# A change to a kernel

A Trainium2 kernel in raw Bass. Each change is traced through the code before it is run; then its result is given, and at the end why.

## The inputs

From the reference program:

~~~python
kernel_name = 'mk_decoder_preln_d1_seqx_r8_1f55f2'
~~~

The reference program's inputs, by name, type and shape:

~~~text
x: float32 [4, 256, 256]
ctx_512: float32 [4, 1601, 64]
L0_attn_wq: float32 [2048, 256]
L0_attn_wk: float32 [512, 256]
L0_attn_wv: float32 [512, 256]
L0_attn_wo: float32 [256, 2048]
L0_xattn_Wq: float32 [256, 256]
L0_xattn_Wkv_expand: float32 [512, 64]
L0_xattn_Wout: float32 [256, 256]
L0_ffn_w_gate: float32 [256, 1024]
L0_ffn_w_up: float32 [256, 1024]
L0_ffn_w_down: float32 [1024, 256]
~~~

## The kernel

This version passes the check below. Parts that the changes do not touch are left out, as marked.

~~~python
from contextlib import ExitStack
import numpy as np
import concourse.bass as bass
from concourse import mybir
ALU = mybir.AluOpType
ACT = mybir.ActivationFunctionType
AX = mybir.AxisListType
F32 = mybir.dt.float32
F32R = mybir.dt.float32r
BF16 = mybir.dt.bfloat16
P = 128
B, S, D = 4, 256, 256
KT = D // P
TT = S // P
H, KV, HD = 32, 8, 64
R = H // KV
HALF = HD // 2
WIN = 32
QB = 32
NQB = S // QB
WK = QB + WIN
PAIRS = KV // 2
GROUPS = KV // 4
QG = GROUPS * R
RG = QG + GROUPS
XH, XD, L = 16, 16, 64
HG = XH * XD // P
HPT = P // XD
XU0, XU1 = 4, 8
XU = XU0 + XU1
WCHUNKS = 8
LATE = 4
WARM = 9
SWAPPED = {2: 2, 4: 3, 6: 2}
UNITS = NQB + XU
FF = 1024
FC = FF // (4 * P)
EPS = 1e-5
MASKED = -1.0e37
LAG_T, LAG_V = 3, 4
V_BLOCKS = 16 * 2 * 2 * (P // QB)
ND = 4
NPT = 4
HEAD = 3
X_FILL = {1: 0, 3: 1, 5: 2, 7: 3, 9: 4, 12: 5}
OUT0_AT = 10
BANK_S, BANK_PT, BANK_O, BANKS_M = 0, 2, 4, (6, 7, 5)
NM = 3
NF = 3
NEXT_USES = [("ln1", 0), ("k0", 1), ("k1", 2), ("q0", 0), ("q1", 1), ("q2", 2), ("q3", 0), ("v0", 1), ("q4", 2), ("v1", 0),
             ("q5", 1), ("q6", 2), ("q7", 0), ("xk", 1), ("xv", 2)]
USES = [("wo0", 0), ("ln1", 1), ("v0", 1), ("wo1", 0), ("ln20", 2), ("xq0", 1), ("v1", 2), ("k0", 1), ("ln21", 0),
        ("k1", 2), ("xq1", 0), ("q0", 1), ("q1", 2), ("q2", 0), ("q3", 1), ("q4", 2), ("out0", 0), ("q5", 1), ("out1", 0),
        ("q6", 2), ("q7", 1), ("ln3", 0), ("xk", 2), ("xv", 1), ("down", 0)]
FFN_USES = [f"{w}{c}{j}" for c in range(FC) for j in range(2) for w in ("gate", "up")]
ORDER = [(u, None, k) for u, k in NEXT_USES]
ORDER += [(u, b, k) for b in range(B) for u, k in USES if b + 1 < B or u not in dict(NEXT_USES)]
PLACE = {(u, b): (k, sum(o[2] == k for o in ORDER[:n])) for n, (u, b, k) in enumerate(ORDER)}
FFN_ORDER = [(u, b) for b in range(B) for u in FFN_USES]
def ring_use(name, b):
    if name in FFN_USES:
        n = FFN_ORDER.index((name, b))
        return NM + n % NF, n // NF
    return PLACE[name, b]
def cross_heads(j):
    if j < XU0:
        return [HPT * (j // 2) + j % 2 + 2 * k for k in range(4)]
    j -= XU0
    return [HPT * (j // 4) + 4 * (j % 2) + j // 2 % 2 + 2 * k for k in range(2)]
def build(nc, x, ctxT, wqk, wv, wo, xwq, xwk, xwv, xwo, wgu, wd, trig, masks, ident, rowmask, out):
    es = ExitStack()
    with es:
        def sb(name, shape, dt=F32):
            return es.enter_context(nc.sbuf_tensor(name, shape, dt))
        def sem(name):
            return es.enter_context(nc.semaphore(name))
# ... lines 77 to 81 left out
        xwv_sb = sb("xwv_sb", [L, D])
# ... lines 83 to 111 left out
        v_sb = sb("v_sb", [P, TT, KV * HD])
        vb = sb("vb", [P, P // QB, TT, PAIRS, HD])
        prob = sb("prob", [P, ND, 512])
        mask_f = prob[:, 0, 0:2 * WK + P]
        warm = prob[:, 1, 0:P]
# ... lines 117 to 120 left out
        ctx_sb = sb("ctx_sb", [L, S])
# ... lines 122 to 124 left out
        with nc.sbuf_tensor("work", [P, 16, S], F32) as work:
            pass
        q4 = sb("q4", [P, 2 * TT, HPT // 2, HG, P], F32R)
        k4 = sb("k4", [P, HPT // 2, 2, HG, S], F32R)
# ... lines 129 to 134 left out
        ps = es.enter_context(nc.psum_tensor("ps", [P, 8, 512], F32))
# ... lines 136 to 141 left out
        s_wk = sem("s_wk")
        s_wq = [sem(f"s_wq{k}") for k in range(QG // 2)]
        s_wv = sem("s_wv")
        s_wrest = [sem(f"s_w{n}") for n in ("wo", "xattn", "d")]
# ... lines 146 to 149 left out
        s_xres = sem("s_xres")
        s_ctx = sem("s_ctx")
        s_zero = sem("s_zero")
        s_cbf = sem("s_cbf")
        s_filled = [sem(f"s_filled{k}") for k in range(NM + NF)]
        s_drained = [sem(f"s_drained{k}") for k in range(NM + NF)]
        s_stats = sem("s_stats")
        s_mom = sem("s_mom")
        s_power = sem("s_power")
        s_var = sem("s_var")
        s_rstd = sem("s_rstd")
        s_xn = sem("s_xn")
        s_sums = sem("s_sums")
        s_kd = sem("s_kd")
        s_vb = sem("s_vb")
        s_x3hi = sem("s_x3hi")
        s_wraw = [sem(f"s_wraw{k}") for k in range(WCHUNKS // 2)]
        s_whi = sem("s_whi")
        s_wlo = sem("s_wlo")
        s_score = sem("s_score")
        s_max = sem("s_max")
        s_sub = sem("s_sub")
        s_exp = sem("s_exp")
        s_sum = sem("s_sum")
        s_inv = sem("s_inv")
        s_norm = sem("s_norm")
        s_tr = sem("s_tr")
# ... lines 177 to 192 left out
        kx = nc.dram_tensor("kx", (2, P, HG * S), F32, kind="Internal").ap()
        qx = nc.dram_tensor("qx", (2, TT, P, HG * P), F32, kind="Internal").ap()
        def bank(name, b):
            k, _ = ring_use(name, b)
            return ps[:, BANKS_M[k] if k < NM else BANK_PT + k - NM, :]
        def half_banks(name, b):
            return bank(name, b).rearrange("p (t n) -> p t n", t=2)
        def quarter_banks(name, b):
            return bank(name, b).rearrange("p (t n) -> p t n", t=4)
        def wait_filled(eng, name, b):
            k, n = ring_use(name, b)
            eng.wait_ge(s_filled[k], n + 1)
        def wait_drained(eng, name, b):
            k, n = ring_use(name, b)
            eng.wait_ge(s_drained[k], n + 1)
        def before(b):
            return b - 1 if b else None
        def filled(name, b):
            return s_filled[ring_use(name, b)[0]]
        def drained(name, b):
            return s_drained[ring_use(name, b)[0]]
        def free_ring(eng, n):
            if (n - 3) % RG < GROUPS:
                eng.wait_ge(s_kd, GROUPS * ((n - 3) // RG) + (n - 3) % RG + 1)
            else:
                eng.wait_ge(s_sums, n - 2)
        flat = lambda w: w.rearrange("p k w c n -> p (k w c n)")
        hi_c = [flat(wgu_hi[:])[:, c * wcols:(c + 1) * wcols] for c in range(WCHUNKS)]
        lo_c = [flat(wgu_lo[:])[:, c * wcols:(c + 1) * wcols] for c in range(WCHUNKS)]
        block = es.enter_context(nc.Block())
        @block.sync
        def _(sp):
            def v_blocks(b):
                for t in range(TT):
                    wait_drained(sp, f"v{t}", b)
                for j in range(P // QB):
                    for own in range(2):
                        at = (j + own) // (P // QB)
                        for e in range(2):
                            src = v_sb[j * QB:(j + 1) * QB, 0:TT - at, :].rearrange("p t (c e d) -> p (t c) e d", e=2, d=HD)
                            to = 64 * e + WIN * (1 - own)
                            dst = vb[to:to + QB, (j + own) % (P // QB), at:]
                            sp.dma_start(dst.rearrange("p t c d -> p (t c) d"), src[:, :, e, :]).then_inc(s_vb, 16)
            def cross_keys(n):
                wait_drained(sp, "xk", n - 2 if n > 1 else None)
                for part in range(2):
                    sp.dma_start(kx[part], k2p[part][:].bitcast(F32).rearrange("p g s -> p (g s)")).then_inc(s_kx, 16)
                sp.wait_ge(s_kx, 32 * n)
                for e in range(2):
                    for c in range(4):
                        sp.dma_start(k4[64 * e + c:64 * e + 64:4, :, e].rearrange("p i g s -> p i (g s)").bitcast(F32),
                                     kx[c // 2].rearrange("(i e d) n -> e d i n", e=2, d=XD)[e]).then_inc(s_k4, 16)
            def cross_queries(b, t):
                n = TT * b + t + 1
                wait_drained(sp, f"xq{t}", b)
# ... lines 248 to 250 left out
                if b:
                    wait_filled(sp, "down", b - 1)
                else:
                    sp.wait_ge(s_wlo, WCHUNKS)
                for c in range(4):
                    sp.dma_start(q4[c::4, t].bitcast(F32).rearrange("p i g n -> p i (g n)"),
                                 qx[c % 2, t].rearrange("(i m) n -> m i n", m=2 * XD)).then_inc(s_q4[t], 16)
            def load_x(b):
                return x[b].rearrange("(t p) d -> p t d", p=P)
            sp.dma_start(x_ln[:, 0], load_x(0)[:, 0]).then_inc(s_xfirst, 16)
            sp.dma_start(x_ln[:, 1], load_x(0)[:, 1]).then_inc(s_xln, 16)
            sp.dma_start(ident_sb[:], ident).then_inc(s_ident, 16)
            for g in (QG, QG + 1):
                sp.dma_start(wqk_sb[:, :, g], wqk[:, :, g]).then_inc(s_wk, 16)
            sp.dma_start(trig_sb[:], trig).then_inc(s_trig, 16)
            sp.dma_start(rowmask_sb[:], rowmask).then_inc(s_rows, 16)
            for g in range(0, QG, 2):
                if g == QG // 2:
                    sp.dma_start(wv_sb[:], wv).then_inc(s_wv, 16)
                sp.dma_start(wqk_sb[:, :, g:g + 2], wqk[:, :, g:g + 2]).then_inc(s_wq[g // 2], 16)
            sp.dma_start(mask_f, masks).then_inc(s_masks, 16)
            sp.dma_start(xwk_sb[:], xwk).then_inc(s_xkv, 16)
            sp.dma_start(xwv_sb[:], xwv).then_inc(s_xkv, 16)
            sp.dma_start(ctx_sb[:], ctxT[0]).then_inc(s_ctx, 16)
            sp.dma_start(x_res[:], load_x(0)).then_inc(s_xres, 16)
            for c in range(WCHUNKS // 2):
                sp.dma_start(raw[:, 2 * c:2 * c + 2, :].rearrange("p c n -> p (c n)"),
                             flat(wgu)[:, 2 * c * wcols:(2 * c + 2) * wcols]).then_inc(s_wraw[c], 16)
            sp.dma_start(wo_sb[:], wo).then_inc(s_wo, 16)
            sp.dma_start(xwq_sb[:], xwq).then_inc(s_xw, 16)
            sp.dma_start(xwo_sb[:], xwo).then_inc(s_xw, 16)
            sp.wait_ge(s_zero, 2)
            v_blocks(None)
            sp.dma_start(wd_sb[:], wd).then_inc(s_wd, 16)
            sp.wait_ge(s_xn, TT)
            sp.dma_start(x_ln[:], load_x(1)).then_inc(s_xln, 16)
            wait_filled(sp, "xv", None)
            sp.dma_start(ctx_sb[:], ctxT[1]).then_inc(s_ctx, 16)
            cross_keys(1)
            for b in range(B):
                if b + 2 < B:
                    sp.wait_ge(s_xn, TT * (3 * b + 2))
                    sp.dma_start(x_ln[:], load_x(b + 2)).then_inc(s_xln, 16)
                for t in range(TT):
                    cross_queries(b, t)
                if b + 1 < B:
                    v_blocks(b)
                if b + 2 < B:
                    wait_filled(sp, "xv", b)
                    sp.dma_start(ctx_sb[:], ctxT[b + 2]).then_inc(s_ctx, 16)
                if b + 1 < B:
                    cross_keys(b + 2)
# ... lines 303 to 309 left out
        def _(pe):
            def claim(name, b):
                k, n = ring_use(name, b)
                if n:
                    pe.wait_ge(s_drained[k], n)
            def transpose_norm(name, b, n):
                claim(name, b)
                o = half_banks(name, b)
                for t in range(TT):
                    mm = transpose_tile(o[:, :, t * P:(t + 1) * P], t, n)
                mm.then_inc(filled(name, b), 1)
            def transpose_tile(o, t, n):
                pe.wait_ge(s_xn, TT * (n - 1) + t + 1)
                for k in range(KT):
                    mm = pe.transpose(o[:, k, :], xn[:, t, k * P:(k + 1) * P], ident_sb[:])
                return mm
            def rope_group(name, b, g, halves=(0, 1)):
                if 0 in halves:
                    claim(name, b)
                o = half_banks(name, b)
                for half in halves:
                    for k in range(KT):
                        mm = pe.matmul(o[:, half, :], wqk_sb[:, k, g, half, :], xnT[:, 0, k, :],
                                       start=(k == 0), stop=(k == KT - 1))
                if 1 in halves:
                    mm.then_inc(filled(name, b), 1)
            def v_tile(name, b, t):
                claim(name, b)
                for k in range(KT):
                    mm = pe.matmul(bank(name, b), xnT[:, 0, k, t * P:(t + 1) * P], wv_sb[:, k, :],
                                   start=(k == 0), stop=(k == KT - 1))
                mm.then_inc(filled(name, b), 1)
            def unit_scores(b, i):
                u = UNITS * b + i
                if u >= 2:
                    if i < 2:
                        pe.wait_ge(s_exp, u - 1)
                    elif i < NQB + 2:
                        pe.wait_ge(s_sub, NQB * b + i - 1)
                    else:
                        pe.wait_ge(s_exp, u - 1)
                o = ps[:, BANK_S + i % 2, :]
                if i < NQB:
                    if i == 0:
                        pe.wait_ge(s_sums, RG * (b + 1))
                        pe.wait_ge(s_kd, GROUPS * (b + 1))
                    at = 0 if i == 0 else WK
                    pe.matmul(o, ident_bf[:], mask_sb[:, at:at + WK].unsqueeze(1).broadcast_to([P, KV, WK]),
                              start=True, stop=False, skip_group_check=True)
                    for p in range(PAIRS):
                        mm = pe.matmul(o[:, p * P:(p + 1) * P], qs[:, p, i].rearrange("p r s -> p (r s)"),
                                       kd[:, p, :, i * QB:i * QB + WK], start=False, stop=(p == PAIRS - 1),
                                       skip_group_check=True)
                else:
                    j = i - NQB
                    if j == 0:
                        pe.wait_ge(s_k4, 128 * (b + 1))
                        pe.wait_ge(s_q4[0], 64 * (b + 1))
                    if j == XU0:
                        pe.wait_ge(s_q4[1], 64 * (b + 1))
                    tile = 0 if j < XU0 else 1
                    heads = cross_heads(j)
                    n, g, keys = len(heads), heads[0] // HPT, (tile + 1) * P
                    pairs = [h % HPT // 4 * 2 + h % 2 for h in heads[::2]]
                    pe.matmul(o.rearrange("p (g k) -> p g k", g=n)[:, :, tile * P:keys], ident_bf[:],
                              mask_sb[:, 2 * WK:].unsqueeze(1).broadcast_to([P, n, P]), start=True, stop=False,
                              skip_group_check=True)
                    for k, pair in enumerate(pairs):
                        mm = pe.matmul(o[:, 2 * k * keys:2 * (k + 1) * keys], q4[:, tile, pair, g, :],
                                       k4[:, pair, :, g, 0:keys], start=False, stop=(2 * k + 2 == n),
                                       skip_group_check=True)
                mm.then_inc(s_score, 1)
            def ffn_banks_free(b):
                for use in FFN_USES[-NF:]:
                    wait_drained(pe, use, b - 1)
            def unit_transpose(b, i):
                u = UNITS * b + i
                pe.wait_ge(s_norm, u + 1)
                if b and i < 2:
                    ffn_banks_free(b)
                if u >= 2:
                    pe.wait_ge(s_pT, u - 1)
                for c in range(4):
                    mm = pe.transpose(ps[:, BANK_PT + i % 2, c * P:(c + 1) * P],
                                      prob[:, i % ND, c * P:(c + 1) * P], ident_sb[:])
                mm.then_inc(s_tr, 1)
            def unit_values(b, i):
                u = UNITS * b + i
                pe.wait_ge(s_pT, u + 1)
                pT_i = pT[:, i % NPT, :].rearrange("p (c n) -> p c n", c=4)
                if i == 0:
                    pe.wait_ge(s_vb, V_BLOCKS * (b + 1))
                    wait_drained(pe, "xk" if b else "xv", before(b))
                    if b:
                        pe.wait_ge(s_o2T, TT * b)
                else:
                    pe.wait_ge(s_oT, NQB * b + i)
                for p in range(PAIRS):
                    for e in range(2):
                        half, at = slice(64 * e, 64 * e + 64), 64 * (p % 2)
                        mm = pe.matmul(ps[at:at + 64, BANK_O + e, p // 2 * P:(p // 2 + 1) * P],
                                       vb[half, i % (P // QB), i // (P // QB), p, :], pT_i[half, p, :],
                                       start=True, stop=True, skip_group_check=True)
                mm.then_inc(s_av, 1)
            def cross_values(b, units):
# ... lines 415 to 417 left out
                if j == 0:
                    wait_drained(pe, "xv", before(b))
                    pe.wait_ge(s_oT, NQB * (b + 1))
                if j == XU0:
                    pe.wait_ge(s_o2T, TT * b + 1)
                tile = 0 if j < XU0 else 1
                for kt in range(tile + 1):
                    for i in units:
                        pT_i = pT[:, i % NPT, :].rearrange("p (c n) -> p c n", c=4)
                        for k, h in enumerate(cross_heads(i - NQB)):
                            quad = h % HPT // 2
                            o = ps[32 * quad:32 * quad + 32, BANK_O, :].rearrange("p (g s) -> p g s", g=HG)
                            mm = pe.matmul(o[:, h // HPT, tile * P:(tile + 1) * P], v2z[:, kt, h, :],
                                           pT_i[:, k * (tile + 1) + kt, :], start=(h % 2 == 0 and kt == 0),
                                           stop=(h % 2 == 1 and kt == tile), skip_group_check=True)
                mm.then_inc(s_av, len(units))
            def window_out(b, t, pair):
                use = f"wo{t}"
                if pair == 0:
                    claim(use, b)
                    pe.wait_ge(s_oT, NQB * b + NQB // TT * (t + 1))
                    if b == 0 and t == 0:
                        pe.wait_ge(s_wo, 16)
                for r in range(R):
                    mm = pe.matmul(half_banks(use, b)[:, 0, :], window_o[t][:, pair, r, :],
                                   wo_sb[:, pair, r, :], start=(pair == 0 and r == 0),
                                   stop=(pair == PAIRS - 1 and r == R - 1))
                if pair == PAIRS - 1:
                    mm.then_inc(filled(use, b), 1)
            def latent_kv(b, n):
                pe.wait_ge(s_ctx, 16 * n)
                claim("xk", b)
                for g in range(HG):
                    mm = pe.matmul(half_banks("xk", b)[:, g, :], xwk_sb[:, g * P:(g + 1) * P], ctx_sb[:],
                                   start=True, stop=True)
                mm.then_inc(filled("xk", b), 1)
                claim("xv", b)
                for t in range(TT):
                    mm = pe.matmul(half_banks("xv", b)[:, t, :], ctx_sb[:, t * P:(t + 1) * P], xwv_sb[:],
                                   start=True, stop=True)
                mm.then_inc(filled("xv", b), 1)
            def cross_norm(b, t, n):
                claim(f"ln2{t}", b)
                if t == 0:
                    pe.wait_ge(s_oT, NQB * (b + 1))
                transpose_tile(quarter_banks(f"ln2{t}", b)[:, 0:KT, :], t, n).then_inc(filled(f"ln2{t}", b), 1)
            def cross_q(b, t):
                claim(f"xq{t}", b)
                wait_drained(pe, f"ln2{t}", b)
                if b == 0 and t == 0:
                    pe.wait_ge(s_xw, 16 * 2)
                for g in range(HG):
                    for k in range(KT):
                        mm = pe.matmul(quarter_banks(f"xq{t}", b)[:, g, :], xwq_sb[:, k, g * P:(g + 1) * P],
                                       xnT[:, 1, k, t * P:(t + 1) * P], start=(k == 0), stop=(k == KT - 1))
                mm.then_inc(filled(f"xq{t}", b), 1)
            def cross_out(b, t):
                pe.wait_ge(s_o2T, TT * b + t + 1)
                claim(f"out{t}", b)
                for g in range(HG):
                    mm = pe.matmul(half_banks(f"out{t}", b)[:, 0, :], o2T[:, g, t * P:(t + 1) * P],
                                   xwo_sb[:, g, :], start=(g == 0), stop=(g == HG - 1))
                mm.then_inc(filled(f"out{t}", b), 1)
            def gate_up(b, c, j):
                for w, name in enumerate(("gate", "up")):
                    use = f"{name}{c}{j}"
                    claim(use, b)
                    by_hi = [(wp, x3_hi, k, m) for m in range(2) for k in range(KT) for wp in (wgu_hi, wgu_lo)]
                    by_lo = [(wgu_hi, x3_lo, k, m) for m in range(2) for k in range(KT)]
                    for n, (wp, xp, k, m) in enumerate(by_hi + by_lo):
                        if xp is x3_lo and use == "gate00":
                            wait_drained(pe, "ln3", b)
                        mm = pe.matmul(half_banks(use, b)[:, m, :], wp[:, k, w, c * 4 + 2 * j + m, :],
                                       xp[:, k, :], start=(n == 0), stop=(xp is x3_lo and k == KT - 1),
                                       skip_group_check=True)
                    mm.then_inc(filled(use, b), 1)
            def down(b, c):
                if c == 0:
                    claim("down", b)
                    if b == 0:
                        pe.wait_ge(s_wd, 16)
                for j in range(4):
                    pe.wait_ge(s_kept, 4 * (FC * b + c) + j + 1)
                    for t in range(TT):
                        mm = pe.matmul(half_banks("down", b)[:, t, :], hidden[:, c, j, t * P:(t + 1) * P],
                                       wd_sb[:, c * 4 + j, :], start=(c == 0 and t == 0 and j == 0),
                                       stop=(c == FC - 1 and j == 3), skip_group_check=True)
                if c == FC - 1:
                    mm.then_inc(filled("down", b), 1)
            def batch(b, more):
                for i in range(HEAD, NQB + LAG_V):
# ... lines 509 to 519 left out
                if more:
                    wait_drained(pe, "ln1", b)
                    v_tile("v0", b, 0)
                window_out(b, 1, pair=0)
# ... lines 524 to 529 left out
                    v_tile("v1", b, 1)
# ... lines 531 to 535 left out
                for i in range(XU + LAG_V):
                    if i in X_FILL and more:
                        rope_group(f"q{X_FILL[i]}", b, X_FILL[i])
                    if i < XU:
# ... lines 540 to 543 left out
                    if 0 <= k < XU0:
                        cross_values(b, [NQB + k])
                    elif k >= XU0 and k % 2:
                        cross_values(b, [NQB + k - 1, NQB + k])
                    if i == OUT0_AT:
                        cross_out(b, 0)
                cross_out(b, 1)
                if more:
                    rope_group("q6", b, 6)
                    rope_group("q7", b, 7)
                transpose_norm("ln3", b, 3 * b + (4 if more else 3))
                if b == 0:
                    pe.wait_ge(s_wlo, WCHUNKS)
                pe.wait_ge(s_x3hi, b + 1)
                for c in range(FC):
                    for j in range(2):
                        gate_up(b, c, j)
                if more:
                    unit_scores(b + 1, 0)
                    latent_kv(b, b + 2)
                down(b, 0)
                if more:
                    unit_scores(b + 1, 1)
                    unit_scores(b + 1, 2)
                down(b, 1)
            pe.wait_ge(s_warm, 1)
            for _ in range(WARM):
                pe.matmul(ps[:, BANK_O, 0:P], warm, warm, start=True, stop=True)
            pe.wait_ge(s_ident, 16)
            transpose_norm("ln1", None, 1)
            wait_drained(pe, "ln1", None)
            pe.wait_ge(s_wk, 16 * GROUPS)
            rope_group("k0", None, QG)
            rope_group("k1", None, QG + 1)
            for g in range(QG):
                pe.wait_ge(s_wq[g // 2], 16)
                rope_group(f"q{g}", None, g)
                if g == QG // 2 - 1:
                    pe.wait_ge(s_wv, 16)
                    v_tile("v0", None, 0)
                if g == QG // 2:
                    v_tile("v1", None, 1)
            pe.wait_ge(s_xkv, 16 * 2)
            latent_kv(None, 1)
            pe.wait_ge(s_cbf, 2)
            pe.wait_ge(s_zero, 2)
            for i in range(HEAD):
                unit_scores(0, i)
            for b in range(B):
                batch(b, b + 1 < B)
        @block.vector
        def _(dve):
            def row_moments(src, which, n, t, addend=None, b=None):
                m = TT * (n - 1) + t + 1
                if addend:
                    use = f"{addend}{t}"
                    wait_filled(dve, use, b)
                    dve.tensor_tensor(src[:, t, :], half_banks(use, b)[:, 0, :], src[:, t, :], ALU.add)\
                       .then_inc(drained(use, b), 1)
                    wait_drained(dve, use, b)
                dve.bn_stats(stats[:, which, t, :], src[:, t, :]).then_inc(s_stats, 1)
                dve.wait_ge(s_stats, m)
                dve.bn_aggr(moments[:, which, t, :], stats[:, which, t, :]).then_inc(s_mom, 1)
                dve.wait_ge(s_mom, m)
                dve.tensor_scalar(vareps[:, which, t:t + 1], moments[:, which, t, 1:2], EPS, None,
                                  ALU.add).then_inc(s_var, 1)
            def normalise(src, which, n, t, prior=None):
                dve.wait_ge(s_rstd, TT * (n - 1) + t + 1)
                if prior:
                    wait_filled(dve, *prior)
                dve.tensor_scalar(xn[:, t, :], src[:, t, :], moments[:, which, t, 0:1],
                                  rstd[:, which, t:t + 1], ALU.subtract, ALU.mult).then_inc(s_xn, 1)
            def rope_group(name, b, n):
                wait_filled(dve, name, b)
                if n > 2:
                    free_ring(dve, n)
                src = half_banks(name, b)
                t = rope[:, (n - 1) % 2]
                dve.tensor_tensor(t[:, 0], src, trig_sb[:, 0:1, :].broadcast_to([P, 2, S]), ALU.mult)
                for at in (0, 64):
                    here = slice(64 - at, P - at)
                    ins = dve.tensor_tensor(t[at:at + 64, 1], src[here],
                                            trig_sb[here, 1:2, :].broadcast_to([64, 2, S]), ALU.mult)
                ins.then_inc(drained(name, b), 1)
# ... lines 628 to 636 left out
            def unit_shape(i):
                return dict(g=8 if i < NQB else (4 if i - NQB < XU0 else 2))
            def unit_max(b, i):
# ... lines 640 to 643 left out
                if i >= NQB:
                    dve.tensor_reduce(mx[:, i % ND, 0:g], src, AX.X, ALU.max, negate=True).then_inc(s_max, 1)
                    return
                dve.tensor_reduce(mx[:, i % ND, 0:g], src, AX.X, ALU.max).then_inc(s_max, 1)
                dve.wait_ge(s_max, u + 1)
                if u >= ND:
# ... lines 650 to 693 left out
            def add_out(b):
                wait_filled(dve, "down", b)
                dve.tensor_tensor(x_res[:], half_banks("down", b), x_res[:], ALU.add)\
                   .then_inc(drained("down", b), 1)
            def queries_rest(b, t):
                dve.wait_ge(s_q2hi, TT * b + t + 1)
                dve.scalar_tensor_tensor(q2p[1][:, t], quarter_banks(f"xq{t}", b)[:, 0:HG, :], XD ** -0.5,
                                         q2p[0][:, t].bitcast(F32), ALU.mult, ALU.subtract)\
                   .then_inc(drained(f"xq{t}", b), 1)
            def keys_rest(b):
# ... lines 704 to 707 left out
                dve.tensor_tensor(k2p[1][:], half_banks("xk", b), k2p[0][:].bitcast(F32), ALU.subtract)\
                   .then_inc(drained("xk", b), 1)
            def next_group(name, b, k):
                rope_group(name, b, RG * (b + 1) + k)
            def batch(b, more):
                for i in range(HEAD, NQB + LAG_V):
                    if i < NQB:
                        unit_max(b, i)
                    if i <= NQB:
                        unit_sum(b, i - 1)
                if more:
                    dve.wait_ge(s_xln, 16 * (b + 2))
                    for t in range(TT):
                        row_moments(x_ln, 0, 3 * b + 2, t)
                    for t in range(TT):
                        normalise(x_ln, 0, 3 * b + 2, t, ("ln3", b - 1) if b else ("ln1", None))
                dve.wait_ge(s_xres, 16 * (b + 1))
                n = 3 * b + (3 if more else 2)
                for t in range(TT):
                    row_moments(x_res, 1, n, t, "wo", b)
                    normalise(x_res, 1, n, t, ("ln1", b) if more else ("ln3", b - 1))
                    if t == 0:
                        queries_rest(b, 0)
                if more:
                    next_group("k0", b, 1)
                    next_group("k1", b, 2)
                queries_rest(b, 1)
                for i in range(XU + LAG_V):
                    if i < XU:
                        unit_max(b, NQB + i)
                    if 1 <= i <= XU:
                        unit_sum(b, NQB + i - 1)
                    if i in X_FILL and more:
                        next_group(f"q{X_FILL[i]}", b, 3 + X_FILL[i])
                    if i == OUT0_AT + 1:
                        row_moments(x_res, 2, n + 1, 0, "out", b)
                    if i == OUT0_AT + 2:
                        normalise(x_res, 2, n + 1, 0, ("ln21", b))
                row_moments(x_res, 2, n + 1, 1, "out", b)
                normalise(x_res, 2, n + 1, 1)
                if more:
                    next_group("q6", b, 9)
                dve.wait_ge(s_x3hi, b + 1)
                dve.tensor_tensor(x3_lo[:], half_banks("ln3", b), x3_hi[:].bitcast(F32), ALU.subtract)\
                   .then_inc(drained("ln3", b), 1)
                if more:
                    next_group("q7", b, 10)
                for j in range(2):
                    chunk_values(b, 0, j)
                sparsify(b, 0)
                for j in range(2):
                    chunk_values(b, 1, j)
                if more:
                    unit_max(b + 1, 0)
                sparsify(b, 1)
                if more:
                    keys_rest(b)
                    for i in range(1, HEAD):
                        unit_max(b + 1, i)
                        unit_sum(b + 1, i - 1)
                add_out(b)
            dve.memset(warm, 0.0).then_inc(s_warm, 1)
            dve.memset(kd[:, :, :, 0:WIN], 0.0)
            dve.memset(v2z[:], 0.0).then_inc(s_zero, 1)
            for t in range(TT):
                dve.wait_ge((s_xfirst, s_xln)[t], 16)
# ... lines 774 to 794 left out
        def _(pool):
            def inverse_root(which, n, tiles=range(TT)):
                for t in tiles:
                    pool.wait_ge(s_var, TT * (n - 1) + t + 1)
                    pool.tensor_tensor(rstd[:, which, t:t + 1], vareps[:, which, t:t + 1], power[:],
                                       ALU.pow).then_inc(s_rstd, 1)
            def rope_sums(name, b, n):
                wait_drained(pool, name, b)
                g = int(name[1:])
                t = rope[:, (n - 1) % 2]
                if name[0] == "q":
                    to = qs[:, 2 * (g // R):2 * (g // R) + 2, :, g % R, :]
                    cos, sin = (t[:, k].rearrange("p c (u s) -> p c u s", s=QB) for k in (0, 1))
                else:
                    to = cos = t[:, 0]
                    sin = t[:, 1]
                pool.tensor_tensor(to, cos, sin, ALU.add).then_inc(s_sums, 1)
            def unit_norm(b, i):
                u = UNITS * b + i
                g = 8 if i < NQB else (4 if i - NQB < XU0 else 2)
                pool.wait_ge(s_inv, u + 1)
                p = prob[:, i % ND, :].rearrange("p (g k) -> p g k", g=g)
                pool.tensor_tensor(p, p, inv[:, i % ND, 0:g].unsqueeze(2).broadcast_to([P, g, 512 // g]),
                                   ALU.mult).then_inc(s_norm, 1)
            def split_weights(c):
                pool.wait_ge(s_whi, c + 1)
                pool.tensor_tensor(lo_c[c], raw[:, c, :], hi_c[c].bitcast(F32), ALU.subtract)\
                    .then_inc(s_wlo, 1)
            def next_group(b, name, k):
                rope_sums(name, b, RG * (b + 1) + k)
            def batch(b, more):
                for i in range(NQB):
                    unit_norm(b, i)
                    if b == 0 and i >= LATE:
                        split_weights(i - LATE)
                if more:
                    inverse_root(0, 3 * b + 2)
                if b == 0:
                    for c in range(NQB - LATE, WCHUNKS):
                        split_weights(c)
                n = 3 * b + (3 if more else 2)
                inverse_root(1, n, (0,))
                inverse_root(1, n, (1,))
                if more:
                    next_group(b, "k0", 1)
                    next_group(b, "k1", 2)
                for i in range(XU + LAG_V):
                    if 1 <= i <= XU:
                        unit_norm(b, NQB + i - 1)
                    if i in X_FILL and more:
                        next_group(b, f"q{X_FILL[i]}", 3 + X_FILL[i])
                    if i == OUT0_AT + 1:
                        inverse_root(2, n + 1, (0,))
                inverse_root(2, n + 1, (1,))
                if more:
                    next_group(b, "q6", 9)
                    next_group(b, "q7", 10)
            pool.memset(power[:], -0.5).then_inc(s_power, 1)
            pool.memset(vb[:, 0, 0], 0.0)
            pool.wait_ge(s_power, 1)
            inverse_root(0, 1)
            pool.memset(k4[:].bitcast(F32), 0.0).then_inc(s_zero, 1)
            for g in range(GROUPS):
                rope_sums(f"k{g}", None, g + 1)
            for g in range(QG):
                rope_sums(f"q{g}", None, GROUPS + g + 1)
            for b in range(B):
                batch(b, b + 1 < B)
        @block.scalar
        def _(act):
            def copy_norm(name, b, which):
                wait_filled(act, name, b)
                act.activation(xnT[:, which], half_banks(name, b), ACT.Copy)\
                   .then_inc(drained(name, b), 1)
            def v_copy(name, b, t):
                wait_filled(act, name, b)
                act.activation(v_sb[:, t, :], bank(name, b), ACT.Copy).then_inc(drained(name, b), 1)
            def keys(G, n):
                act.wait_ge(s_sums, n)
                for e in range(2):
                    ins = act.activation(kd[:, 2 * G:2 * G + 2, e, WIN:], rope[:, (n - 1) % 2, 0], ACT.Copy,
                                         scale=rowmask_sb[:, HPT + e:HPT + e + 1])
                ins.then_inc(s_kd, 1)
            def swap_halves(name, b, g):
                wait_filled(act, name, b)
                earlier = [h for h in SWAPPED if h < g and SWAPPED[h] == SWAPPED[g]]
                if earlier:
                    wait_drained(act, f"q{earlier[-1]}", b)
                for at in (0, 64):
                    to = prob[at:at + 64, SWAPPED[g], :].rearrange("p (c s) -> p c s", c=2)
                    ins = act.activation(to, half_banks(name, b)[64 - at:P - at], ACT.Copy, scale=-1.0)
                ins.then_inc(s_swap, 1)
            def cross_norm(b, t):
                wait_filled(act, f"ln2{t}", b)
                act.activation(xnT[:, 1, :, t * P:(t + 1) * P], quarter_banks(f"ln2{t}", b)[:, 0:KT, :], ACT.Copy)\
                   .then_inc(drained(f"ln2{t}", b), 1)
            def cross_queries(b, t):
                wait_filled(act, f"xq{t}", b)
                act.activation(q2p[0][:, t], quarter_banks(f"xq{t}", b)[:, 0:HG, :], ACT.Copy,
                               scale=XD ** -0.5).then_inc(s_q2hi, 1)
            def unit_exp(b, i):
                u = UNITS * b + i
                if i < NQB:
                    act.wait_ge(s_sub, NQB * b + i + 1)
                    act.activation(prob[:, i % ND, :], prob[:, i % ND, :], ACT.Exp, scale=HD ** -0.5)\
                       .then_inc(s_exp, 1)
                    return
                act.wait_ge(s_max, u + 1)
                act.wait_ge(s_tr, u - ND + 1)
                g = 4 if i - NQB < XU0 else 2
                k = 512 // g
                for h in range(g):
                    ins = act.activation(prob[:, i % ND, h * k:(h + 1) * k],
                                         ps[:, BANK_S + i % 2, h * k:(h + 1) * k], ACT.Exp,
                                         bias=mx[:, i % ND, h:h + 1], accum_out=total[:, i % ND, h:h + 1])
                ins.then_inc(s_exp, 1)
            def unit_pT(b, i):
                u = UNITS * b + i
                act.wait_ge(s_tr, u + 1)
                if u >= NPT:
                    act.wait_ge(s_av, u - NPT + 1)
                act.activation(pT[:, i % NPT, :], ps[:, BANK_PT + i % 2, :], ACT.Copy).then_inc(s_pT, 1)
            def unit_out(b, i):
                act.wait_ge(s_av, UNITS * b + i + 1)
                n = NQB // TT
                o = window_o[i // n][:, :, :, i % n * QB:(i % n + 1) * QB].rearrange("p (e c) r s -> p e c r s", e=2)
                act.activation(o, ps[:, BANK_O:BANK_O + 2, 0:2 * P].rearrange("p e (c r s) -> p e c r s", c=PAIRS // 2, r=R),
                               ACT.Copy).then_inc(s_oT, 1)
            def cross_outputs(b, t):
                act.wait_ge(s_av, UNITS * b + NQB + (XU0, XU)[t])
                tile = slice(t * P, (t + 1) * P)
                act.activation(o2T[:, :, tile], ps[:, BANK_O, :].rearrange("p (g s) -> p g s", g=HG)[:, :, tile],
                               ACT.Copy).then_inc(s_o2T, 1)
            def latent_kv(b):
                wait_filled(act, "xk", b)
                if b is not None:
                    act.wait_ge(s_kx, 32 * (b + 1))
                act.activation(k2p[0][:], half_banks("xk", b), ACT.Copy).then_inc(s_k2hi, 1)
                wait_filled(act, "xv", b)
                src = half_banks("xv", b).rearrange("p t (h e d) -> p t h e d", h=XH // 2, e=2)
                for e in range(2):
                    for t in range(TT):
                        ins = act.activation(v2z[:, t, e::2, e * XD:(e + 1) * XD], src[:, t, :, e, :], ACT.Copy)
                ins.then_inc(drained("xv", b), 1)
            def round_weights(c):
                act.wait_ge(s_wraw[c // 2], 16)
                act.activation(hi_c[c], raw[:, c, :], ACT.Copy).then_inc(s_whi, 1)
            def gate(b, c, j):
                use = f"gate{c}{j}"
                wait_filled(act, use, b)
                act.activation(hidden[:, c, 2 * j:2 * j + 2, :], half_banks(use, b), ACT.Silu)\
                   .then_inc(drained(use, b), 1)
            def magnitudes(b, c, j):
                wait_drained(act, f"up{c}{j}", b)
                if c:
                    act.wait_ge(s_beats, FC * b + c)
                act.activation(mag[:, 2 * j:2 * j + 2, :], hidden[:, c, 2 * j:2 * j + 2, :], ACT.Abs)\
                   .then_inc(s_mag, 1)
            def batch(b, more):
                for i in range(HEAD, NQB + LAG_V):
                    if i == NQB + LAG_V - 1 and more:
                        copy_norm("ln1", b, 0)
                    if LAG_T <= i < NQB + LAG_T:
                        unit_pT(b, i - LAG_T)
                    if i >= LAG_V:
                        unit_out(b, i - LAG_V)
                    if i < NQB:
                        unit_exp(b, i)
                if more:
                    v_copy("v0", b, 0)
                for t in range(TT):
                    cross_norm(b, t)
                    cross_queries(b, t)
                    if more:
                        if t == 0:
                            v_copy("v1", b, 1)
                        else:
                            keys(0, RG * (b + 1) + 1)
                for i in range(XU + LAG_T):
                    if i >= LAG_T:
                        unit_pT(b, NQB + i - LAG_T)
                    if i < XU:
                        unit_exp(b, NQB + i)
                    if i == 0 and more:
                        keys(1, RG * (b + 1) + 2)
                    if i == XU0 + LAG_V - 1:
                        cross_outputs(b, 0)
                cross_outputs(b, 1)
                wait_filled(act, "ln3", b)
                act.activation(x3_hi[:], half_banks("ln3", b), ACT.Copy).then_inc(s_x3hi, 1)
                for c in range(FC):
                    for j in range(2):
                        gate(b, c, j)
                    for j in range(2):
                        magnitudes(b, c, j)
                if more:
                    unit_exp(b + 1, 0)
                    latent_kv(b)
                    for i in range(1, HEAD):
                        unit_exp(b + 1, i)
                    wait_filled(act, "down", b)
            copy_norm("ln1", None, 0)
            act.wait_ge(s_rows, 16)
            for G in range(GROUPS):
                keys(G, G + 1)
            for g in SWAPPED:
                swap_halves(f"q{g}", None, g)
                if g // 2 in (1, 2):
                    v_copy(f"v{g // 2 - 1}", None, g // 2 - 1)
            for c in range(WCHUNKS):
                round_weights(c)
            act.wait_ge(s_zero, 2)
            latent_kv(None)
            for i in range(HEAD):
                unit_exp(0, i)
            for b in range(B):
                batch(b, b + 1 < B)
def constants():
    inv_freq = (1.0 / np.float32(10000.0) ** (np.arange(0, HD, 2, dtype=np.float32) / np.float32(HD)))
    angle = np.arange(S, dtype=np.float32)[:, None] * inv_freq.astype(np.float32)[None, :]
    cos, sin = np.cos(angle).T, np.sin(angle).T
    trig = np.tile(np.stack([cos, sin], axis=1), (4, 1, 1)).astype(np.float32)
    trig[P // 2:, 1] *= -1
    q, k = np.arange(QB)[:, None], np.arange(WK)[None, :]
    hidden = (k > WIN + q) | (k < q)
    first = hidden | (k < WIN)
    later = np.arange(P)[None, :] > np.arange(P)[:, None]
    masks = np.concatenate([np.tile(first, (R, 1)), np.tile(hidden, (R, 1)), later], axis=1)
    masks = np.where(masks, MASKED, 0.0).astype(np.float32)
    heads = np.arange(P)[:, None] // XD == np.arange(HPT)[None, :]
    of_pair = np.arange(P)[:, None] // QB % 2 == np.arange(2)[None, :]
    rowmask = np.concatenate([heads, of_pair], axis=1).astype(np.float32)
    return trig, masks, np.eye(P, dtype=np.float32), rowmask
def kernel(x, ctx_512, L0_attn_wq, L0_attn_wk, L0_attn_wv, L0_attn_wo, L0_xattn_Wq, L0_xattn_Wkv_expand,
# ... lines 1029 to 1031 left out
    a = np.asarray
    q = a(L0_attn_wq).reshape(GROUPS, 2, 2, R, 2, HALF, D).transpose(6, 0, 3, 1, 4, 2, 5).reshape(D, QG, 2, P)
    k = a(L0_attn_wk).reshape(GROUPS, 2, 2, 2, HALF, D).transpose(5, 0, 1, 3, 2, 4).reshape(D, GROUPS, 2, P)
    by_k = lambda w: w.reshape(KT, P, *w.shape[1:]).swapaxes(0, 1)
# ... lines 1036 to 1055 left out
    for name, v in arrays.items():
        feeds[f"in_{name}"] = np.ascontiguousarray(v)
        args[name] = nc.dram_tensor(f"in_{name}", v.shape, F32, kind="ExternalInput").ap()
    args["out"] = nc.dram_tensor("out_0", (B, S, D), F32, kind="ExternalOutput").ap()
# ... lines 1060 to 1063 left out
~~~

## The check

Each version is built for the chip and then run in the instruction-level simulator with its race detector on. The run must end, and the outputs must be finite and agree with the reference within bounds. A version can fail by a data race, a semaphore race, a deadlock, NaN or inf, wrong values, a read of memory that it has not written, or a refusal by the build. The simulator fills memory that was never written with NaN and refuses most reads of bytes that still belong to an earlier tile.

## Change 1, to the kernel above

~~~diff
--- before.py
+++ after.py
@@ -30,7 +30,7 @@
 XU = XU0 + XU1
 WCHUNKS = 8
 LATE = 4
-WARM = 9
+WARM = 10
 SWAPPED = {2: 2, 4: 3, 6: 2}
 UNITS = NQB + XU
 FF = 1024
@@ -39,6 +39,7 @@
 MASKED = -1.0e37
 LAG_T, LAG_V = 3, 4
 V_BLOCKS = 16 * 2 * 2 * (P // QB)
+V_SECOND = V_BLOCKS - 2 * 16
 ND = 4
 NPT = 4
 HEAD = 3
@@ -47,8 +48,8 @@
 BANK_S, BANK_PT, BANK_O, BANKS_M = 0, 2, 4, (6, 7, 5)
 NM = 3
 NF = 3
-NEXT_USES = [("ln1", 0), ("k0", 1), ("k1", 2), ("q0", 0), ("q1", 1), ("q2", 2), ("q3", 0), ("v0", 1), ("q4", 2), ("v1", 0),
-             ("q5", 1), ("q6", 2), ("q7", 0), ("xk", 1), ("xv", 2)]
+NEXT_USES = [("ln1", 0), ("k0", 1), ("k1", 2), ("q0", 0), ("q1", 1), ("q2", 2), ("q3", 0), ("v0", 1), ("q4", 2), ("q5", 0),
+             ("q6", 1), ("q7", 2), ("v1", 0), ("xv", 1), ("xk", 2)]
 USES = [("wo0", 0), ("ln1", 1), ("v0", 1), ("wo1", 0), ("ln20", 2), ("xq0", 1), ("v1", 2), ("k0", 1), ("ln21", 0),
         ("k1", 2), ("xq1", 0), ("q0", 1), ("q1", 2), ("q2", 0), ("q3", 1), ("q4", 2), ("out0", 0), ("q5", 1), ("out1", 0),
         ("q6", 2), ("q7", 1), ("ln3", 0), ("xk", 2), ("xv", 1), ("down", 0)]
@@ -161,6 +162,7 @@
         s_xn = sem("s_xn")
         s_sums = sem("s_sums")
         s_kd = sem("s_kd")
+        s_vfirst = sem("s_vfirst")
         s_vb = sem("s_vb")
         s_x3hi = sem("s_x3hi")
         s_wraw = [sem(f"s_wraw{k}") for k in range(WCHUNKS // 2)]
@@ -222,17 +224,21 @@
         block = es.enter_context(nc.Block())
         @block.sync
         def _(sp):
-            def v_blocks(b):
-                for t in range(TT):
+            def v_blocks(b, tiles=(0, TT), done=s_vb):
+                first, last = tiles
+                for t in range(first, last):
                     wait_drained(sp, f"v{t}", b)
                 for j in range(P // QB):
                     for own in range(2):
                         at = (j + own) // (P // QB)
+                        if first + at == TT:
+                            continue
                         for e in range(2):
-                            src = v_sb[j * QB:(j + 1) * QB, 0:TT - at, :].rearrange("p t (c e d) -> p (t c) e d", e=2, d=HD)
+                            src = v_sb[j * QB:(j + 1) * QB, first:min(last, TT - at), :]
+                            src = src.rearrange("p t (c e d) -> p (t c) e d", e=2, d=HD)
                             to = 64 * e + WIN * (1 - own)
-                            dst = vb[to:to + QB, (j + own) % (P // QB), at:]
-                            sp.dma_start(dst.rearrange("p t c d -> p (t c) d"), src[:, :, e, :]).then_inc(s_vb, 16)
+                            dst = vb[to:to + QB, (j + own) % (P // QB), first + at:min(last + at, TT)]
+                            sp.dma_start(dst.rearrange("p t c d -> p (t c) d"), src[:, :, e, :]).then_inc(done, 16)
             def cross_keys(n):
                 wait_drained(sp, "xk", n - 2 if n > 1 else None)
                 for part in range(2):
@@ -280,11 +286,12 @@
             sp.dma_start(xwq_sb[:], xwq).then_inc(s_xw, 16)
             sp.dma_start(xwo_sb[:], xwo).then_inc(s_xw, 16)
             sp.wait_ge(s_zero, 2)
-            v_blocks(None)
+            v_blocks(None, (0, 1), s_vfirst)
             sp.dma_start(wd_sb[:], wd).then_inc(s_wd, 16)
+            v_blocks(None, (1, TT))
             sp.wait_ge(s_xn, TT)
             sp.dma_start(x_ln[:], load_x(1)).then_inc(s_xln, 16)
-            wait_filled(sp, "xv", None)
+            wait_filled(sp, "xk", None)
             sp.dma_start(ctx_sb[:], ctxT[1]).then_inc(s_ctx, 16)
             cross_keys(1)
             for b in range(B):
@@ -397,9 +404,12 @@
                 u = UNITS * b + i
                 pe.wait_ge(s_pT, u + 1)
                 pT_i = pT[:, i % NPT, :].rearrange("p (c n) -> p c n", c=4)
+                if i == (0 if b else P // QB):
+                    pe.wait_ge(s_vb, V_SECOND + V_BLOCKS * b)
                 if i == 0:
-                    pe.wait_ge(s_vb, V_BLOCKS * (b + 1))
-                    wait_drained(pe, "xk" if b else "xv", before(b))
+                    if b == 0:
+                        pe.wait_ge(s_vfirst, V_BLOCKS)
+                    wait_drained(pe, "xk", before(b))
                     if b:
                         pe.wait_ge(s_o2T, TT * b)
                 else:
@@ -444,18 +454,22 @@
                                    stop=(pair == PAIRS - 1 and r == R - 1))
                 if pair == PAIRS - 1:
                     mm.then_inc(filled(use, b), 1)
-            def latent_kv(b, n):
-                pe.wait_ge(s_ctx, 16 * n)
+            def latent_values(b, n=None):
+                if n:
+                    pe.wait_ge(s_ctx, 16 * n)
+                claim("xv", b)
+                for t in range(TT):
+                    mm = pe.matmul(half_banks("xv", b)[:, t, :], ctx_sb[:, t * P:(t + 1) * P], xwv_sb[:],
+                                   start=True, stop=True)
+                mm.then_inc(filled("xv", b), 1)
+            def latent_keys(b, n=None):
+                if n:
+                    pe.wait_ge(s_ctx, 16 * n)
                 claim("xk", b)
                 for g in range(HG):
                     mm = pe.matmul(half_banks("xk", b)[:, g, :], xwk_sb[:, g * P:(g + 1) * P], ctx_sb[:],
                                    start=True, stop=True)
                 mm.then_inc(filled("xk", b), 1)
-                claim("xv", b)
-                for t in range(TT):
-                    mm = pe.matmul(half_banks("xv", b)[:, t, :], ctx_sb[:, t * P:(t + 1) * P], xwv_sb[:],
-                                   start=True, stop=True)
-                mm.then_inc(filled("xv", b), 1)
             def cross_norm(b, t, n):
                 claim(f"ln2{t}", b)
                 if t == 0:
@@ -560,7 +574,8 @@
                         gate_up(b, c, j)
                 if more:
                     unit_scores(b + 1, 0)
-                    latent_kv(b, b + 2)
+                    latent_keys(b, b + 2)
+                    latent_values(b)
                 down(b, 0)
                 if more:
                     unit_scores(b + 1, 1)
@@ -571,6 +586,8 @@
                 pe.matmul(ps[:, BANK_O, 0:P], warm, warm, start=True, stop=True)
             pe.wait_ge(s_ident, 16)
             transpose_norm("ln1", None, 1)
+            for _ in range(2):
+                pe.matmul(ps[:, BANK_O, 0:P], warm, warm, start=True, stop=True)
             wait_drained(pe, "ln1", None)
             pe.wait_ge(s_wk, 16 * GROUPS)
             rope_group("k0", None, QG)
@@ -581,10 +598,10 @@
                 if g == QG // 2 - 1:
                     pe.wait_ge(s_wv, 16)
                     v_tile("v0", None, 0)
-                if g == QG // 2:
-                    v_tile("v1", None, 1)
+            v_tile("v1", None, 1)
             pe.wait_ge(s_xkv, 16 * 2)
-            latent_kv(None, 1)
+            latent_values(None, 1)
+            latent_keys(None)
             pe.wait_ge(s_cbf, 2)
             pe.wait_ge(s_zero, 2)
             for i in range(HEAD):
@@ -851,9 +868,11 @@
                     next_group(b, "q7", 10)
             pool.memset(power[:], -0.5).then_inc(s_power, 1)
             pool.memset(vb[:, 0, 0], 0.0)
+            pool.memset(k4[:, 0:2].bitcast(F32), 0.0)
             pool.wait_ge(s_power, 1)
             inverse_root(0, 1)
-            pool.memset(k4[:].bitcast(F32), 0.0).then_inc(s_zero, 1)
+            pool.wait_ge(s_xn, TT)
+            pool.memset(k4[:, 2:].bitcast(F32), 0.0).then_inc(s_zero, 1)
             for g in range(GROUPS):
                 rope_sums(f"k{g}", None, g + 1)
             for g in range(QG):
@@ -925,11 +944,12 @@
                 tile = slice(t * P, (t + 1) * P)
                 act.activation(o2T[:, :, tile], ps[:, BANK_O, :].rearrange("p (g s) -> p g s", g=HG)[:, :, tile],
                                ACT.Copy).then_inc(s_o2T, 1)
-            def latent_kv(b):
+            def latent_keys(b):
                 wait_filled(act, "xk", b)
                 if b is not None:
                     act.wait_ge(s_kx, 32 * (b + 1))
                 act.activation(k2p[0][:], half_banks("xk", b), ACT.Copy).then_inc(s_k2hi, 1)
+            def latent_values(b):
                 wait_filled(act, "xv", b)
                 src = half_banks("xv", b).rearrange("p t (h e d) -> p t h e d", h=XH // 2, e=2)
                 for e in range(2):
@@ -989,7 +1009,8 @@
                         magnitudes(b, c, j)
                 if more:
                     unit_exp(b + 1, 0)
-                    latent_kv(b)
+                    latent_keys(b)
+                    latent_values(b)
                     for i in range(1, HEAD):
                         unit_exp(b + 1, i)
                     wait_filled(act, "down", b)
@@ -999,14 +1020,18 @@
                 keys(G, G + 1)
             for g in SWAPPED:
                 swap_halves(f"q{g}", None, g)
-                if g // 2 in (1, 2):
-                    v_copy(f"v{g // 2 - 1}", None, g // 2 - 1)
-            for c in range(WCHUNKS):
+                if g == QG // 2:
+                    v_copy("v0", None, 0)
+            v_copy("v1", None, 1)
+            act.wait_ge(s_zero, 2)
+            latent_values(None)
+            latent_keys(None)
+            for c in range(WCHUNKS // 2):
                 round_weights(c)
-            act.wait_ge(s_zero, 2)
-            latent_kv(None)
             for i in range(HEAD):
                 unit_exp(0, i)
+            for c in range(WCHUNKS // 2, WCHUNKS):
+                round_weights(c)
             for b in range(B):
                 batch(b, b + 1 < B)
 def constants():
~~~

### Trace

1. Hunks, in order.
- `WARM` goes from 9 to 10: matmuls into bank 4 from `prob[:, 1, 0:P]`.
- `V_SECOND` is a new constant.
- `NEXT_USES` reorders v1, q5, q6, q7, xv, xk over slots 0, 1, 2 (banks 6, 7, 5).
- `s_vfirst` is a new semaphore.
- `v_blocks` gains `tiles` and `done`.
- SP calls it twice, with the `wd` load between, and waits for xk before reloading `ctx_sb`.
- `unit_values` has new waits on `s_vb`, `s_vfirst` and xk.
- PE `latent_kv` is split in two; startup runs values then keys, and v1 moves after q7.
- Two extra warm matmuls follow ln1.
- The Pool memset of `k4` is split, with a wait on `s_xn` before the second half.
- ACT `latent_kv` is split; at startup v0 copies after swap q4 and v1 after swap q6, and `round_weights` 4..7 come after three `unit_exp`.

2. Counts in `v_blocks`. `V_BLOCKS` is 16*2*2*4 = 256. For tiles (0,1), `at` is 1 only for j=3, own=1; `first + at` is 1, so nothing is skipped. That gives 16 DMAs and 256 on `s_vfirst`. For tiles (1,2), j=3, own=1 gives `first + at == TT` and skips two DMAs. The remaining 14 give 224 on `s_vb`, and `V_SECOND` = 256 - 32 = 224. Default calls add 256 each, so batch b is complete at 224 + 256b, which is the awaited value. The counts agree.

3. Shapes and coverage. First call: src `0:min(1, 2-at)` is 0:1; dst `at:min(1+at, 2)` is 0:1, or 1:2 for j=3, own=1. Second call: src 1:2, dst 1:2. Default call: src 0:2-at, dst at:2, as before. Are all bytes of `vb` written before a read? Units 0..3 read `vb[half, i, 0]`, filled by the first call, with the own=1 part of slot 0 coming from `pool.memset(vb[:, 0, 0], 0.0)`. Unit 4 reads slot 0 of tile 1: the own=1 rows come from the first call and the own=0 rows from the second. PE has waited on both by `i == P // QB`. Units 5..7 come after the same wait. Nothing is missing.

4. Could a partial count pass either wait? Both awaited values are totals of every DMA issued on that semaphore so far. `v_blocks(0)` waits for v0 and v1 of batch 0 to be drained. ACT copies v0 only after `unit_out(0, 7)`, hence after PE passed the 224 wait. Later increments cannot meet that wait. The same chain keeps ACT from overwriting `v_sb` while the startup DMAs read it. Second-call writes touch tile 1 while PE reads tile 0, so the bytes are disjoint.

5. Ring at startup. Slot 0: ln1, q0, q3, q5, v1. Slot 1: k0, q1, v0, q6, xv. Slot 2: k1, q2, q4, q7, xk. Each has five uses, as the old table did, so indices for every later use stay unchanged. PE issues ln1, k0, k1, q0..q3, v0, q4, q5, q6, q7, v1, xv, xk, which matches the table. In the batches PE issues xk, then xv, and `USES` has that order.

6. Is there a cycle at startup? q6 claims slot 1 after v0 is drained. ACT drains v0 after swap q4, which needs q4 filled, and q4 needs only q2 drained. Swap q6 needs q6 filled and q2 drained. v1 needs q5 drained; xv needs q6; xk needs q7. ACT then copies v1, waits `s_zero`, and takes xv and xk in fill order. The start of the Vector stream is left out; xk now needs its q7 drain where it formerly needed q5's, and the printed lines do not show its place. No cycle appears in what is printed.

7. Bank 5 is both slot 2 and `BANK_O + 1`. Before unit 0 writes it, slot 2's last startup use must be drained. That use is now xk, and the wait reads `wait_drained(pe, "xk", before(b))`. For b > 0 it is xk of b-1 in slot 2, as before. This removes xv from the b=0 wait, but xv sits in bank 7, and `cross_values` has its own `wait_drained(pe, "xv", before(b))`. Neither bank nor `v2z` is left open.

8. `ctx_sb` reload. SP formerly waited for xv, then the last reader; now xk is last and SP waits for xk. The Trainium skill's TensorE page states that MATMULs start and complete in program order, so xk filled implies xv's reads are over. In batches xv is last and SP still waits for `"xv", b`. PE's `s_ctx` wait stands on the first half in both places.

9. Pool. Could `pool.wait_ge(s_xn, TT)` block for ever? `s_xn` needs `s_rstd`, given by `inverse_root(0, 1)` just above, and the x loads, which SP issues before its `s_zero` wait. The visible Vector code increments its half of `s_zero` before waiting for x. Do waiters on `s_zero` cover the first half of `k4` and `vb`? The increment is on the last Pool memset. A core starts instruction N+1 only after its own share of N, so completion across all eight cores covers each core's earlier shares of the same partitions. `k4[:, 0:2]` and `k4[:, 2:]` cover all four, and the consumer DMA follows SP's `s_zero` wait. Closed.

10. Extra warm matmuls. Bank 4 is first used by `unit_values` with start=True, and nobody printed reads it earlier. `warm` is slot 1 of `prob`; swaps use slots 2 and 3, and masks slot 0. Unit 1 overwrites slot 1 only after its score, a later PE instruction. The reads complete first.

11. Weight rounding. `s_whi` still rises in chunk order. Pool's `split_weights(0)` follows `unit_norm(0, 4)`, and chunks 4..7 follow all eight norms; ACT rounds 4..7 before batch 0. Their inputs wait on `s_wraw`, whose DMAs SP issues before any blocking wait. SP's q4 write still waits `s_wlo` 8, and PE waits it before `gate_up`. `unit_exp(0, 0..2)` needs scores and `s_sub`, not the late chunks. No loop forms.

12. ACT latent order. `latent_values(None)` writes `v2z` after `act.wait_ge(s_zero, 2)`, so the Vector memset precedes it. `latent_keys(None)` follows, and `s_k2hi` rises once. `v_copy` arguments and buffers are unchanged, and every renamed function has its callers renamed in the printed lines.

13. Weighing. No fault was followed to a failure. The riskiest new access is PE's read of `vb` at units 0 to 4 while second-tile DMAs run; the waits at 256 on `s_vfirst` and `V_SECOND + V_BLOCKS * b` close it, by the counts in step 2. The residual doubt is the unprinted Vector startup order against the new ring. The forecast is a pass.

Verdict before the run: it passes the check (chance of passing: 88 in 100).

### Result

The version passed the check.

## Why change 1 passed

A near version failed with a semaphore race:

~~~text
SemaphoreRace: PE (I-450) waits for semaphore $142 s_vb >= 256, which can be met by SP (I-78) (incremented it to 16), SP (I-79) (incremented it to 32), SP (I-80) (incremented it to 48), SP (I-81) (incremented it to 64), SP (I-82) (incremented it to 80), SP (I-83) (incremented it to 96), SP (I-84) (incremented it to 112), SP (I-85) (incremented it to 128), SP (I-86) (incremented it to 144), SP (I-87) (incremented it to 160), SP (I-88) (incremented it to 176), SP (I-89) (incremented it to 192), SP (I-90) (incremented it to 208), SP (I-91) (incremented it to 224), SP (I-92) (incremented it to 240), SP (I-93) (incremented it to 256) and also by SP (I-92) (incremented it to 240), SP (I-93) (incre [cut]
~~~

From that version to this one:

~~~diff
--- before.py
+++ after.py
@@ -40,5 +40,5 @@
 LAG_T, LAG_V = 3, 4
 V_BLOCKS = 16 * 2 * 2 * (P // QB)
-V_FIRST = V_BLOCKS, 2 * V_BLOCKS - 2 * 16
+V_SECOND = V_BLOCKS - 2 * 16
 ND = 4
 NPT = 4
@@ -163,4 +163,5 @@
         s_sums = sem("s_sums")
         s_kd = sem("s_kd")
+        s_vfirst = sem("s_vfirst")
         s_vb = sem("s_vb")
         s_x3hi = sem("s_x3hi")
@@ -224,5 +225,5 @@
         @block.sync
         def _(sp):
-            def v_blocks(b, tiles=(0, TT)):
+            def v_blocks(b, tiles=(0, TT), done=s_vb):
                 first, last = tiles
                 for t in range(first, last):
@@ -238,5 +239,5 @@
                             to = 64 * e + WIN * (1 - own)
                             dst = vb[to:to + QB, (j + own) % (P // QB), first + at:min(last + at, TT)]
-                            sp.dma_start(dst.rearrange("p t c d -> p (t c) d"), src[:, :, e, :]).then_inc(s_vb, 16)
+                            sp.dma_start(dst.rearrange("p t c d -> p (t c) d"), src[:, :, e, :]).then_inc(done, 16)
             def cross_keys(n):
                 wait_drained(sp, "xk", n - 2 if n > 1 else None)
@@ -286,5 +287,5 @@
             sp.dma_start(xwo_sb[:], xwo).then_inc(s_xw, 16)
             sp.wait_ge(s_zero, 2)
-            v_blocks(None, (0, 1))
+            v_blocks(None, (0, 1), s_vfirst)
             sp.dma_start(wd_sb[:], wd).then_inc(s_wd, 16)
             v_blocks(None, (1, TT))
@@ -404,9 +405,9 @@
                 pe.wait_ge(s_pT, u + 1)
                 pT_i = pT[:, i % NPT, :].rearrange("p (c n) -> p c n", c=4)
-                if b == 0 and i in (0, P // QB):
-                    pe.wait_ge(s_vb, V_FIRST[i // (P // QB)])
+                if i == (0 if b else P // QB):
+                    pe.wait_ge(s_vb, V_SECOND + V_BLOCKS * b)
                 if i == 0:
-                    if b:
-                        pe.wait_ge(s_vb, V_FIRST[1] + V_BLOCKS * b)
+                    if b == 0:
+                        pe.wait_ge(s_vfirst, V_BLOCKS)
                     wait_drained(pe, "xk", before(b))
                     if b:
~~~

The place most easily broken is PE's wait before unit 0 reads `vb`. At startup SP issues 16 first-tile DMAs (256), the `wd_sb` load, then 14 second-tile DMAs (224), and no wait on the first group's completion separates the groups.

In the near version both groups ran `then_inc(s_vb, 16)`, and PE waited for 256, then for `V_FIRST[1]` = 480. The message names that 256 wait and lists SP I-78 to I-93, 16 increments reaching 256, then says "and also by" another set, which is cut off. Likely that set mixes in second-tile DMAs, so 256 could be reached with a first-tile block missing.

The deciding rule, for DMAs in flight on one semaphore and a `>=` wait: an increment that the wait does not count must be ordered after the wait or after the increments that it counts. The message reports a breach of it: "can be met by" one set "and also by" another. The DMA page gives the chip's reason: engines finish independently, and DMAs in flight on one semaphore can fill each other's count.

Here `v_blocks(None, (0, 1), s_vfirst)` gives the first group its own semaphore. `s_vfirst` reaches 256 only when all 16 have landed. `s_vb` reaches 224 only when all 14 have; the next 256 start after v0 and v1 of batch 0 are drained, which lies behind PE's 224 wait. The kernel before the change waited for the total of one undivided group.

The trace in hindsight. Step 4 decided it: "Both awaited values are totals of every DMA issued on that semaphore so far", joined to the chain through ACT's v0 copy after `unit_out(0, 7)`. Recounted: 16 DMAs give 256, 14 give 224, and batch b waits for 224 + 256b.



Step 6 left the Vector startup order open because it is not printed, and step 9 took the startup increments of `s_xn` from the same left-out part. The passing run settles both for the simulator: no deadlock arose.

To carry over. When one group of DMAs on a semaphore is split so that a consumer can start on the first part, check whether the later part can be in flight before the first part has landed. If it can, a threshold on the shared semaphore below the total of both parts does not show that the first part has landed.
